# A change to a kernel

A Trainium2 kernel in Tile. Each change is traced through the code before it is run; then its result is given, and at the end why.

## The reference

~~~python
import numpy as np
import jax
import jax.numpy as jnp
def _softmax(x, axis=-1):
    return jax.nn.softmax(x, axis=axis)
def _gelu(x):
    return jax.nn.gelu(x, approximate=True)
def _silu(x):
    return jax.nn.silu(x)
def _sigmoid(x):
    return jax.nn.sigmoid(x)
def _layernorm(x, axis=-1, eps=1e-05):
    m = jnp.mean(x, axis=axis, keepdims=True)
    v = jnp.var(x, axis=axis, keepdims=True)
    return (x - m) / jnp.sqrt(v + eps)
def _scatter_add(tgt, idx, src, axis=0):
    return tgt.at[idx].add(src)
def _segment_sum(src, seg, n):
    return jax.ops.segment_sum(src, seg, n)
kernel_name = 'mk_sandwich_d1_jaxref_r4_4b1031'
def setup_inputs(seed: int=0):
    np.random.seed(seed)
    _w = jnp.asarray
    def _L0_attn_setup():
        import jax, jax.numpy as jnp
        import numpy as np
        EPS = 1e-05
        key = jax.random.key(seed)
        ks = jax.random.split(key, 6)
        B, T, H = (4, 512, 512)
        scale = 2 ** (-2.5) * (6.0 / (H + H)) ** 0.5
        return {'hidden_states': jax.random.normal(ks[0], (B, T, H), dtype=jnp.float32), 'Wi': jax.random.normal(ks[1], (H, H), dtype=jnp.float32) * scale, 'Wf': jax.random.normal(ks[2], (H, H), dtype=jnp.float32) * scale, 'Wg': jax.random.normal(ks[3], (H, H), dtype=jnp.float32) * scale, 'Wo': jax.random.normal(ks[4], (H, H), dtype=jnp.float32) * scale, 'gnorm_w': jnp.ones((H,), dtype=jnp.float32)}
    _L0_attn_in = _L0_attn_setup()
    def _L0_ffn_setup():
        import jax, jax.numpy as jnp
        import numpy as np
        B, S, D, H = (4, 512, 512, 2048)
        def fwht(x):
            orig_shape = x.shape
            n = orig_shape[-1]
            x = x.reshape(-1, n)
            h = 1
            while h < n:
                xb = x.reshape(-1, n // (2 * h), 2, h)
                a = xb[:, :, 0, :]
                b = xb[:, :, 1, :]
                x = jnp.stack([a + b, a - b], axis=2).reshape(-1, n)
                h *= 2
            scale = jnp.asarray(1.0 / np.sqrt(n), dtype=x.dtype)
            return (x * scale).reshape(orig_shape)
        key = jax.random.key(seed)
        kx, k1, k2, k3 = jax.random.split(key, 4)
        x = jax.random.normal(kx, (B, S, D), dtype=jnp.float32)
        W1 = jax.random.normal(k1, (H, D), dtype=jnp.float32) * (1.0 / np.sqrt(D))
        W2 = jax.random.normal(k2, (D, H), dtype=jnp.float32) * (1.0 / np.sqrt(H))
        W3 = jax.random.normal(k3, (H, D), dtype=jnp.float32) * (1.0 / np.sqrt(D))
        return {'x': x, 'W1': W1, 'W2': W2, 'W3': W3}
    _L0_ffn_in = _L0_ffn_setup()
    _d = {'L0_attn_hidden_states': _L0_attn_in['hidden_states'], 'L0_attn_Wi': _L0_attn_in['Wi'], 'L0_attn_Wf': _L0_attn_in['Wf'], 'L0_attn_Wg': _L0_attn_in['Wg'], 'L0_attn_Wo': _L0_attn_in['Wo'], 'L0_attn_gnorm_w': _L0_attn_in['gnorm_w'], 'L0_ffn_W1': _L0_ffn_in['W1'], 'L0_ffn_W2': _L0_ffn_in['W2'], 'L0_ffn_W3': _L0_ffn_in['W3']}
    _x0 = _d['L0_attn_hidden_states']
    _d['L0_attn_hidden_states'] = jax.random.normal(jax.random.fold_in(jax.random.key(seed), 1), (4, 512, 512), dtype=_x0.dtype)
    del _x0
    return _d
def reference(L0_attn_hidden_states, L0_attn_Wi, L0_attn_Wf, L0_attn_Wg, L0_attn_Wo, L0_attn_gnorm_w, L0_ffn_W1, L0_ffn_W2, L0_ffn_W3):
    def _L0_attn_ref(hidden_states, Wi, Wf, Wg, Wo, gnorm_w):
        import jax, jax.numpy as jnp
        import numpy as np
        EPS = 1e-05
        i = jnp.einsum('bth,dh->btd', hidden_states, Wi)
        f = jnp.einsum('bth,dh->btd', hidden_states, Wf)
        g = jnp.einsum('bth,dh->btd', hidden_states, Wg)
        gate = jax.nn.sigmoid(f)
        v = jax.nn.silu(i) * (1.0 - gate)
        def combine(c1, c2):
            a1, b1 = c1
            a2, b2 = c2
            return (a1 * a2, a2 * b1 + b2)
        _, o = jax.lax.associative_scan(combine, (gate, v), axis=1)
        rms = o * jax.lax.rsqrt(jnp.mean(o * o, axis=-1, keepdims=True) + EPS)
        o = rms * gnorm_w * g * jax.nn.sigmoid(g)
        return jnp.einsum('btd,hd->bth', o, Wo)
    def _L0_ffn_ref(x, W1, W2, W3):
        import jax, jax.numpy as jnp
        import numpy as np
        B, S, D, H = (4, 512, 512, 2048)
        def fwht(x):
            orig_shape = x.shape
            n = orig_shape[-1]
            x = x.reshape(-1, n)
            h = 1
            while h < n:
                xb = x.reshape(-1, n // (2 * h), 2, h)
                a = xb[:, :, 0, :]
                b = xb[:, :, 1, :]
                x = jnp.stack([a + b, a - b], axis=2).reshape(-1, n)
                h *= 2
            scale = jnp.asarray(1.0 / np.sqrt(n), dtype=x.dtype)
            return (x * scale).reshape(orig_shape)
        up_gate = jnp.einsum('bsd,hd->bsh', x, W1)
        up_lin = jnp.einsum('bsd,hd->bsh', x, W3)
        hidden = jax.nn.silu(up_gate) * up_lin
        hidden = fwht(hidden)
        out = jnp.einsum('bsh,dh->bsd', hidden, W2)
        return out
    x = L0_attn_hidden_states
    x = x + _layernorm(_L0_attn_ref(_layernorm(x, axis=-1), L0_attn_Wi, L0_attn_Wf, L0_attn_Wg, L0_attn_Wo, L0_attn_gnorm_w), axis=-1)
    x = x + _layernorm(_L0_ffn_ref(_layernorm(x, axis=-1), L0_ffn_W1, L0_ffn_W2, L0_ffn_W3), axis=-1)
    return x
_drawn_inputs = setup_inputs
def setup_inputs(seed=0):
    import zlib
    import numpy as np
    out = dict(_drawn_inputs(seed))
    spreads = {'L0_attn_gnorm_w': (1.0, 0.2)}
    factors = {}
    for name, (base, spread) in spreads.items():
        noise = np.random.default_rng([zlib.crc32(name.encode()), seed]).standard_normal(out[name].shape)
        drawn = base * np.exp(spread * noise) if base else spread * noise
        out[name] = jnp.asarray(drawn.astype(out[name].dtype))
    for name, factor in factors.items():
        out[name] = (out[name] * factor).astype(out[name].dtype)
    return out
~~~

## The kernel

This version passes the check below.

~~~python
from collections import deque
from contextlib import ExitStack
from functools import partial
import concourse.bass as bass
import concourse.tile as tile
from concourse import mybir
from concourse.bass import ts
from concourse.masks import make_identity
from concourse._compat import with_exitstack
F32 = mybir.dt.float32
AF = mybir.ActivationFunctionType
ALU = mybir.AluOpType
P = 128
EPS = 1e-5
A11, A12, A21, A22, S1, S2, S4 = range(7)
S3 = A21
B11, B21, B22, B12, T1, T2, T4 = range(7)
T3 = B12
W2 = 0, 4, 5, 3, 6, 2, 1
ORDER = (
    ("P1", A11, B11, "X", True),
    ("P2", A12, B21, "Y", True),
    ("P6", S2, T2, "X", False),
    ("P5", S1, T1, "Z", True),
    ("P7", S3, T3, "X", False),
    ("P3", S4, B22, "Z", False),
    ("P4", A22, T4, "X", False),
)
@with_exitstack
def kernel_body(
    ctx: ExitStack,
    tc: tile.TileContext,
    x: bass.AP,
    wi: bass.AP,
    wf: bass.AP,
    wg: bass.AP,
    wo: bass.AP,
    gnorm: bass.AP,
    w1: bass.AP,
    w2: bass.AP,
    w3: bass.AP,
    had: bass.AP,
    out: bass.AP,
):
    nc = tc.nc
    B, T, D = x.shape
    FF = w1.shape[1]
    NT = T // P
    ND = D // P
    NF = FF // P
    NJ = NF // 2
    NU = NF // 2
    NS = 2
    H = T // 2
    URGENT, SOON = 400, 200
    assert B == 4 and T == 512 and D == 512
    const = ctx.enter_context(tc.tile_pool(name="const", bufs=1))
    xpool = ctx.enter_context(tc.tile_pool(name="x", bufs=3))
    stream = ctx.enter_context(tc.tile_pool(name="stream", bufs=5))
    stream2 = ctx.enter_context(tc.tile_pool(name="stream2", bufs=4))
    work = ctx.enter_context(tc.tile_pool(name="work", bufs=1))
    small = ctx.enter_context(tc.tile_pool(name="small", bufs=2))
    psum = ctx.enter_context(tc.tile_pool(name="psum", bufs=8, space=bass.MemoryType.PSUM))
    scratch = ctx.enter_context(
        tc.tile_pool(name="scratch", bufs=1, space=bass.MemoryType.DRAM)
    )
    ctx.enter_context(
        tc.manual_schedule(engines={mybir.EngineType.PE, mybir.EngineType.SP})
    )
    def bank(name):
        return psum.tile([P, 2, H], F32, tag="ps", name=name)
    fill = deque()
    def slot():
        if fill:
            make = fill.popleft()
            if make is not None:
                make()
    beside = {}
    acts = deque()
    scaled = deque()
    sums = deque()
    pace = {}
    FULL, SLOW, NONE = (
        {"P2": a, "P7": b, "P3": c}
        for a, b, c in ((1, 1, 3), (0, 1, 1), (0, 0, 0))
    )
    pace.update(FULL)
    def run(products, dense):
        pieces = {0: 1, 2: 1, 3: 1, 5: 1, 6: 1} if dense else {0: 1, 3: 2}
        for k, make in enumerate(products):
            make()
            for _ in range(min(pieces.get(k, 0), len(acts))):
                with behind("copy"):
                    acts.popleft()()
            for other in beside.pop(k, ()):
                other()
            if dense or k in (1, 3, 5, 6):
                slot()
    def flush():
        while fill:
            slot()
    xs = {}
    def load_x(b):
        xs[b] = xpool.tile([P, NT, D], F32, tag="x", name=f"x_{b}")
        for i in range(NT):
            eng = nc.scalar if b == 0 else nc.sync
            last = eng.dma_start(out=xs[b][:, i, :], in_=x[b, ts(i, P), :])
        return last
    saved = {}
    def combine_left(t, eng, steps=(0, 1)):
        if 0 in steps:
            eng.tensor_add(t[:, S1], t[:, A21], t[:, A22])
            eng.tensor_sub(t[:, S2], t[:, S1], t[:, A11])
        if 1 not in steps:
            return
        eng.tensor_sub(t[:, S3], t[:, A11], t[:, A21])
        return eng.tensor_sub(t[:, S4], t[:, A12], t[:, S2])
    def combine_right(t, eng):
        eng.tensor_sub(t[:, T1], t[:, B12], t[:, B11])
        read["T2"] = eng.tensor_sub(t[:, T2], t[:, B22], t[:, T1])
        eng.tensor_sub(t[:, T3], t[:, B22], t[:, B12])
        eng.tensor_sub(t[:, T4], t[:, B21], t[:, T2])
    def kept(key, t):
        name = "_".join(map(str, key))
        saved[key] = scratch.tile([P, 7, H], F32, tag=name, name=f"s_{name}")
        nc.gpsimd.dma_start(out=saved[key], in_=t)
    def stream_tile(key, b, pool=stream):
        return pool.tile([P, 7, H], F32, tag="w", name="_".join(map(str, (*key, b))))
    def again(key, b, pool=stream):
        t = stream_tile(key, b, pool)
        nc.sync.dma_start(out=t, in_=saved[key])
        return t
    def weight(src, name, m, b):
        key = name, m
        if key in saved:
            return again(key, b).rearrange("p s (c f) -> p s c f", c=2)
        t = stream_tile(key, b)
        half = src.shape[1] // 2
        for h in range(2):
            cols = slice(h * half + m * P, h * half + (m + 1) * P)
            nc.sync.dma_start(
                out=t[:, 2 * h : 2 * h + 2].rearrange("p k (c f) -> p (k c) f", c=2),
                in_=src[:, cols].rearrange("(p c) f -> p c f", p=P),
            )
        uncombined.append((key, t))
        return t.rearrange("p s (c f) -> p s c f", c=2)
    uncombined = []
    def combine_weights(n=None, steps=(0, 1)):
        for _ in range(len(uncombined) if n is None else n):
            key, t = uncombined.pop(0)
            read["combined"] = combine_left(t, nc.vector, steps)
            if 1 in steps:
                kept(key, t)
            else:
                uncombined.append((key, t))
    attn_w, ffn_w = {}, {}
    def load_attn_w(b, u):
        if u < 2:
            attn_w[b, u] = weight(wi, "wi", u, b), weight(wf, "wf", u, b)
        else:
            attn_w[b, u] = weight(wg, "wg", 0, b), weight(wg, "wg", 1, b)
    def load_ffn_w(b, m):
        ffn_w[b, m] = weight(w1, "w1", m, b), weight(w3, "w3", m, b)
    h_sb = const.tile([P, P], F32, tag="had", name="had")
    nc.sync.dma_start(out=h_sb, in_=had)
    gn_sb = const.tile([P, ND], F32, tag="gn", name="gn")
    def load_constants():
        nc.gpsimd.dma_start(out=gn_sb, in_=gnorm.rearrange("(c p) -> p c", p=P))
    ident = const.tile([P, P], F32, tag="ident", name="ident")
    make_identity(nc, ident)
    half_t = const.tile([P, 1], F32, tag="half", name="half")
    nc.vector.memset(half_t, 0.5)
    unused_t = const.tile([P, 1], F32, tag="unused", name="unused")
    power_t = const.tile([P, NT], F32, tag="power", name="power")
    nc.vector.memset(power_t, -0.5)
    ones_t = const.tile([P, 1], F32, tag="ones", name="ones")
    nc.vector.memset(ones_t, 1.0)
    read = {}
    def behind(what):
        return tc.issue_after(read[what].ins)
    def inverse_root(mv, eps, name):
        n = mv.shape[1]
        r = small.tile([P, n], F32, tag="rs", name=f"rs_{name}", bufs=8)
        if isinstance(eps, float):
            read["rs"] = nc.vector.tensor_scalar(r, mv[:, :, 1], eps, None, ALU.add)
        else:
            nc.vector.tensor_add(r, mv[:, :, 1], eps)
        read["power"] = nc.gpsimd.tensor_tensor(r, r, power_t[:, 0:n], ALU.pow)
        return r
    xns, xnd = {}, {}
    ON_TENSOR = ("a", 0), ("a", 1)
    def normalize_tiles(b, name, i0, n, later=False):
        if (name, b) not in xns:
            xns[name, b] = work.tile(
                [P, NT, D], F32, tag="wide", name=f"xn_{name}_{b}", bufs=3
            )
        t = xns[name, b]
        st = small.tile([P, n, 6], F32, tag=f"st{n}", name=f"st_{name}_{b}_{i0}")
        mv = small.tile([P, n, 2], F32, tag=f"mv{n}", name=f"mv_{name}_{b}_{i0}")
        for k in range(n):
            nc.vector.bn_stats(st[:, k, :], xs[b][:, i0 + k, :])
            nc.vector.bn_aggr(mv[:, k, :], st[:, k, :])
        r = inverse_root(mv, EPS, f"{name}_{b}_{i0}")
        nb = small.tile([P, n], F32, tag="nb", name=f"nb_{name}_{b}_{i0}", bufs=8)
        def bias():
            read["nb"] = nc.vector.scalar_tensor_tensor(
                nb, mv[:, :, 0], -1.0, r, ALU.mult, ALU.mult
            )
        if later != "bias":
            bias()
        def apply(tiles=range(n)):
            if later == "bias":
                bias()
            for k in tiles:
                x_t, to = xs[b][:, i0 + k, :], t[:, i0 + k, :]
                if (name, b) not in ON_TENSOR:
                    x_t = x_t.rearrange("p (i a c) -> p i c a", c=ND, a=32)
                    to = to.rearrange("p (i c a) -> p i c a", c=ND, a=32)
                read["xn"] = nc.scalar.activation(
                    to, x_t, AF.Identity, bias=nb[:, k : k + 1], scale=r[:, k : k + 1]
                )
            if (name, b) not in ON_TENSOR:
                if (name, b) not in xnd:
                    xnd[name, b] = scratch.tile(
                        [NT, P, D], F32, tag=f"xn_{name}_{b}", name=f"xnd_{name}_{b}"
                    )
                if tiles[-1] == n - 1:
                    nc.gpsimd.dma_start(
                        out=xnd[name, b][i0 : i0 + n].rearrange("t p d -> p t d"),
                        in_=t[:, i0 : i0 + n, :],
                    )
        if later:
            return apply
        apply()
    def normalize_first():
        for i in range(NT):
            with ExitStack() as order:
                if i:
                    order.enter_context(behind("rs" if i == 1 else "nb"))
                apply = normalize_tiles(0, "a", i, 1, "bias")
                if i == NT - 1:
                    return apply
                apply()
            read["xn", i] = read["xn"]
    class OutputNorm:
        def __init__(self, b, y, eps, name):
            self.b, self.y, self.eps, self.name = b, y, eps, name
            self.st = small.tile([P, NT, 2, 6], F32, tag="sto", name=f"st_{name}_{b}")
            self.mv = small.tile([P, NT, 2], F32, tag="mvo", name=f"mv_{name}_{b}")
        def quarter(self, i, j, tiles=(0, 1)):
            for t in tiles:
                nc.vector.bn_stats(
                    self.st[:, 2 * i + t, j, :], self.y[:, i, t, ts(j, H)]
                )
        def half(self, i, then, at_once=False):
            b, mv = self.b, self.mv[:, 2 * i : 2 * i + 2]
            eps = self.eps if isinstance(self.eps, float) else self.eps[b][:, 2 * i : 2 * i + 2]
            name = f"{self.name}_{b}_{i}"
            with tc.high_priority(offset=SOON * i):
                for t in range(2):
                    nc.vector.bn_aggr(mv[:, t, :], self.st[:, 2 * i + t])
                r = inverse_root(mv, eps, name)
                nm = small.tile([P, 2], F32, tag="nb", name=f"nm_{name}", bufs=8)
                self.last = nc.vector.tensor_scalar(nm, mv[:, :, 0], -1.0, None, ALU.mult)
            def residual(t):
                x_t = xs[b][:, 2 * i + t, :]
                nc.vector.scalar_tensor_tensor(
                    x_t, self.y[:, i, t, :], r[:, t : t + 1], x_t, ALU.mult, ALU.add
                )
            def piece(t):
                y_t = self.y[:, i, t, :]
                nc.scalar.activation(y_t, y_t, AF.Identity, bias=nm[:, t : t + 1])
                if at_once and t == 0:
                    return
                for k in range(2) if at_once else (t,):
                    then(partial(residual, k), k)
            for t in range(2):
                if at_once:
                    with tc.high_priority(offset=SOON * i):
                        piece(t)
                else:
                    acts.append(partial(piece, t))
    xts = {}
    def transposes(b, name):
        xn = xns.pop((name, b))
        xt = work.tile([P, 7, 2, H], F32, tag="xt", name=f"xt_{name}_{b}", bufs=2)
        xts[name, b] = xt
        pt = []
        def make(h):
            if h == 0:
                pt.extend(bank(f"pt_{name}_{b}_{c}") for c in range(ND))
            for i in range(2 * h, 2 * h + 2):
                for c in range(ND):
                    nc.tensor.transpose(pt[c][:, h, ts(i % 2, P)], xn[:, i, c::ND], ident)
            with tc.high_priority(offset=URGENT):
                for c in range(ND):
                    to = xt[:, (B11, B12)[h] if c < 2 else (B21, B22)[h], c % 2, :]
                    if c % 2 and (h == 0 or (name, b) == ("a", 0)):
                        read["first"] = nc.scalar.copy(to, pt[c][:, h, :])
                    else:
                        read["xt"] = nc.vector.tensor_copy(to, pt[c][:, h, :])
                if h:
                    combine_right(xt, nc.vector)
        return [partial(make, h) for h in range(2)]
    folds = {}
    def load_fold(b, name, tag="wide"):
        G = T // 64
        if tag == "ht":
            t = [
                work.tile([P, G, P], F32, tag=tag, name=f"fold_{name}_{b}_{h}", bufs=4)
                for h in range(2)
            ]
        else:
            both = work.tile([P, 2, G, P], F32, tag=tag, name=f"fold_{name}_{b}", bufs=3)
            t = [both[:, h] for h in range(2)]
        folds[name, b] = t
        rows = xnd[name, b].rearrange("t p d -> (t p) d")
        for h in range(2):
            for i in range(4):
                nc.sync.dma_start(
                    out=t[h][ts(i, 32)],
                    in_=rows[ts(h, H), ts(i, P)].rearrange("(g q) k -> q g k", q=32),
                )
    def transpose_fold(b, name):
        fold = folds.pop((name, b))
        xt = work.tile([P, 7, 2, H], F32, tag="xt", name=f"xt_{name}_{b}", bufs=2)
        xts[name, b] = xt
        def make(h):
            if h == 2:
                combine_right(xt, nc.vector)
                return
            for c in range(ND):
                to = xt[:, (B11, B12)[h] if c < 2 else (B21, B22)[h], c % 2]
                nc.vector.transpose(
                    to.rearrange("p (g q) -> p g q", q=32), fold[h][:, :, ts(c, 32)]
                )
        return [partial(make, h) for h in range(3)]
    def seven(name, multiply, quarter, done=None, add=False, by_tile=False):
        ps = {}
        def make(what, a, bb, which, first):
            if first:
                ps[which] = bank(f"{which}_{name}")
            multiply(ps[which], a, bb, first)
            split = by_tile and what == "P4"
            q = {"P1": (0, 0), "P5": (1, 1), "P6": (0, 1), "P2": (0, 0), "P7": (1, 1),
                 "P3": (0, 1), "P4": (1, 0)}[what]
            to = quarter(*q)
            with tc.high_priority(offset=URGENT):
                if split:
                    for t in range(2):
                        nc.vector.tensor_add(to[:, t], ps[which][:, t], to[:, t])
                        done(*q, t)
                elif what in ("P2", "P7", "P3") or add:
                    read[what] = nc.vector.tensor_add(to, ps[which], to)
                else:
                    read["copy"] = nc.scalar.copy(to, ps[which])
            if what in ("P2", "P7", "P3", "P4") and done is not None and not split:
                done(*q)
            if what in ("P2", "P7", "P3") and not by_tile:
                while scaled and scaled[0][0] == 0:
                    acts.append(scaled.popleft()[1])
                for entry in scaled:
                    entry[0] -= 1
                for _ in range(min(pace[what], len(sums))):
                    with tc.issue_after(read[what].ins):
                        sums.popleft()()
        return [partial(make, *step) for step in ORDER]
    def project(ws, xt, name, after, dense=False):
        d = work.tile([P, 2, 2, T], F32, tag="d", name=f"d_{name}", bufs=2)
        def multiply(ps, a, bb, first):
            for n, w in enumerate(ws):
                for c in range(2):
                    nc.tensor.matmul(
                        ps[:, n, :], w[:, a, c, :], xt[:, bb, c, :],
                        start=first and n == 0 and c == 0, stop=c == 1,
                        skip_group_check=True,
                    )
        def done(i, j):
            if (i, j) == (1, 0):
                after(d)
        run(seven(name, multiply, lambda i, j: d[:, :, i, ts(j, H)], done), dense)
    def into_left(t, a, b2, c=None):
        to = t[:, 0:4] if c is None else t[:, 0:4, c]
        nc.vector.tensor_mul(
            to.rearrange("p (t k) f -> p k t f", t=2),
            a.rearrange("p k (t f) -> p k t f", t=2),
            b2.rearrange("p k (t f) -> p k t f", t=2),
        )
    os_, ogs, ves = {}, {}, {}
    def attn_unit(b, u, dense=False):
        def gates(d):
            v, gate = d[:, 0], d[:, 1]
            nc.scalar.activation(gate, gate, AF.Tanh, scale=0.5)
            nc.scalar.activation(v, v, AF.Silu)
            nc.vector.scalar_tensor_tensor(v, gate, 1.0, v, ALU.subtract, ALU.mult)
            nc.scalar.activation(gate, gate, AF.Identity, bias=half_t, scale=0.5)
            if u == 0:
                os_[b] = work.tile([P, 2, 2, T], F32, tag="o", name=f"o_{b}")
            def scan(h):
                nc.vector.tensor_tensor_scan(
                    os_[b][:, u, h, :], gate[:, h, :], v[:, h, :], 0.0, ALU.mult, ALU.add
                )
            def second():
                with behind("P7"), tc.high_priority(offset=URGENT):
                    scan(1)
            scan(0)
            beside.setdefault(4, []).append(second)
        def output_gate(d):
            o = os_[b]
            og = work.tile([P, 7, 2, H], F32, tag="og", name=f"og_{b}")
            for m in range(2):
                nc.scalar.activation(d[:, m], d[:, m], AF.Silu)
                with tc.high_priority(offset=SOON if b == 1 else 0):
                    into_left(og, o[:, m], d[:, m], m)
            with tc.high_priority(offset=SOON if b == 1 else 0):
                combine_left(og, nc.vector)
            ogs[b] = og
            def square(m):
                nc.scalar.activation(o[:, m], o[:, m], AF.Square)
                if m:
                    nc.vector.tensor_add(o[:, 0], o[:, 0], o[:, 1])
                    nc.vector.tensor_add(o[:, 0, 0], o[:, 0, 0], o[:, 0, 1])
            acts.insert(1, partial(square, 1))
            acts.appendleft(partial(square, 0))
        project(
            attn_w.pop((b, u)), xts["a", b], f"a_{b}_{u}", gates if u < 2 else output_gate,
            dense,
        )
    def squares(b):
        o = os_.pop(b)
        ss = psum.tile([P, NT], F32, tag="ps", name=f"ss_{b}")
        for i in range(NT):
            nc.tensor.matmul(
                ss[:, i : i + 1], o[:, 0, 0, ts(i, P)], ones_t, start=True, stop=True
            )
        ves[b] = small.tile([P, NT], F32, tag="ve", name=f"ve_{b}")
        nc.vector.tensor_scalar(ves[b], ss, EPS / D, 4 * EPS * EPS, ALU.mult, ALU.add)
    wo_t = {}
    def attn_out(b):
        y = {}
        w = wo_t[0] if b < 3 else [again(("wo", c), b, stream2) for c in range(2)]
        def multiply(ps, a, bb, first):
            og = ogs[b]
            if not y:
                y[0] = work.tile([P, 2, 2, D], F32, tag="wide", name=f"y_{b}", bufs=3)
            for t in range(2):
                for c in range(2):
                    nc.tensor.matmul(
                        ps[:, t, :], og[:, a, c, ts(t, P)], w[c][:, bb, :],
                        start=first and t == 0 and c == 0, stop=c == 1,
                        skip_group_check=True,
                    )
        def done(i, j):
            with tc.high_priority(offset=SOON):
                if (i, j) == (0, 0):
                    y[1] = OutputNorm(b, y[0], ves, "y")
                sums.append(partial(y[1].quarter, i, j))
                def norm(residual, t):
                    sums.append(residual)
                    if t == 0:
                        return
                    def scales():
                        apply = normalize_tiles(b, "f", 2 * i, 2, True)
                        scaled.extend([1, partial(apply, range(t, t + 1))] for t in range(2))
                    sums.append(scales)
                if j == 1 - i:
                    sums.append(partial(y[1].half, i, norm))
        steps = seven(f"y_{b}", multiply, lambda i, j: y[0][:, i, :, ts(j, H)], done)
        return steps[:4] + [partial(squares, b)] + steps[4:]
    hts, outs = {}, {}
    def ffn_unit(b, m, dense=False):
        def hidden(d):
            nc.scalar.activation(d[:, 0], d[:, 0], AF.Silu)
            ht = work.tile([P, 7, H], F32, tag="ht", name=f"ht_{b}_{m}", bufs=4)
            into_left(ht, d[:, 0], d[:, 1])
            combine_left(ht, nc.vector)
            hts[b, m] = ht
        project(ffn_w.pop((b, m)), xts["f", b], f"f_{b}_{m}", hidden, dense)
    down_w = {}
    def load_down_w(b, part):
        for m in range(part * NS, (part + 1) * NS):
            down_w[b, m] = again(("w2", m), b, stream2)
    def ffn_out(b, part):
        ms = range(part * NS, (part + 1) * NS)
        w = {m: down_w.pop((b, m)) for m in ms}
        def multiply(ps, a, bb, first):
            if b not in outs:
                outs[b] = work.tile([P, 2, 2, D], F32, tag="wide", name=f"f_{b}", bufs=3)
            for t in range(2):
                for m in ms:
                    nc.tensor.matmul(
                        ps[:, t, :], hts[b, m][:, a, ts(t, P)], w[m][:, W2[bb], :],
                        start=first and t == 0 and m == ms[0], stop=m == ms[-1],
                        skip_group_check=True,
                    )
        norm = {}
        end = b == B - 1 and ms[-1] == NU - 1
        held = []
        def done(i, j, tile=None):
            if not norm:
                norm[0] = OutputNorm(b, outs[b], EPS, "f")
            def store(residual, t):
                if not end:
                    sums.append(residual)
                    if t:
                        sums.append(partial(stores, range(2 * i, 2 * i + 2)))
                    return
                held.append(residual)
                if len(held) == NT:
                    with tc.issue_after(norm[0].last.ins):
                        for make in held:
                            make()
                    stores(range(NT))
            def stores(tiles):
                for t in tiles:
                    if b < B - 1:
                        eng = nc.gpsimd
                    else:
                        eng = nc.scalar if t == NT - 2 else nc.sync
                    eng.dma_start(out=out[b, ts(t, P), :], in_=xs[b][:, t, :])
            if not end:
                sums.append(partial(norm[0].quarter, i, j))
                if j == 1 - i:
                    sums.append(partial(norm[0].half, i, store))
                return
            with tc.high_priority(offset=SOON * i):
                norm[0].quarter(i, j, (0, 1) if tile is None else (tile,))
            if j == 1 - i and tile != 0:
                norm[0].half(i, store, True)
        return seven(
            f"po_{b}_{part}", multiply, lambda i, j: outs[b][:, i, :, ts(j, H)],
            done if ms[-1] == NU - 1 else None, add=part > 0, by_tile=end,
        )
    def load_wo():
        w = [stream_tile(("wo", c), 0, stream2) for c in range(2)]
        for c in range(2):
            for k, blocks in enumerate(((B11, B12), (B21, B22))):
                row = (2 * k + c) * P
                nc.sync.dma_start(
                    out=w[c][:, blocks[0] : blocks[1] + 1 : blocks[1] - blocks[0]],
                    in_=wo[row : row + P].rearrange("p (n f) -> p n f", n=2),
                )
        return w
    def scale_wo(w, c):
        for k, blocks in enumerate(((B11, B12), (B21, B22))):
            t = w[c][:, blocks[0] : blocks[1] + 1 : blocks[1] - blocks[0]]
            g = gn_sb[:, 2 * k + c : 2 * k + c + 1]
            nc.scalar.activation(t, t, AF.Identity, scale=g)
    def combine_wo(w):
        for c in range(2):
            combine_right(w[c], nc.vector)
            kept(("wo", c), w[c])
    w2_h = scratch.tile([P, NF, D], F32, tag="w2h", name="w2_h")
    w2_rows = w2.rearrange("(r p) f -> p r f", p=P)
    w2_quarters = w2.rearrange("(r u l) f -> l r u f", u=2, l=P // 2)
    HALVES = 2
    w2_p = []
    def chunks(j):
        r = NU * (j // 4) + j // 2 % 2 + 4 * (j % 2)
        return slice(r, r + 3, 2)
    def load_w2(pieces):
        for j in pieces:
            if j in (4, 5):
                t = stream2.tile([P, 3, D], F32, tag="w", name=f"w2p_{j}")
            else:
                t = work.tile([P, 3, D], F32, tag="ht", name=f"w2p_{j}", bufs=4)
            if j >= HALVES:
                for b, r in enumerate((chunks(j).start, chunks(j).start + 2)):
                    nc.sync.dma_start(
                        out=t[ts(b, P // 2), 0:2, :], in_=w2_quarters[:, r, :, :]
                    )
            else:
                rows = w2_rows[:, chunks(j), :]
                for k in ((0, 1), (1, 2)) if j == 0 else ((0, 2),):
                    nc.sync.dma_start(
                        out=t[:, k[0] : k[1], :], in_=rows[:, k[0] : k[1], :]
                    )
            w2_p.append(t)
    def transform_high(j, k):
        p = psum.tile([P, D], F32, tag="ps", name=f"h_{j}_{k}")
        t = w2_p[j]
        nc.tensor.matmul(p, h_sb, t[:, k, :], start=True, stop=True)
        nc.scalar.mul(t[:, k, :], p, 1.0 / FF**0.5)
    def butterfly_u(j):
        t = w2_p[j]
        nc.vector.tensor_add(t[:, 2], t[:, 0], t[:, 1])
        nc.vector.tensor_sub(t[:, 0], t[:, 0], t[:, 1])
    def transform_quarters(j):
        ps = [psum.tile([P, D], F32, tag="ps", name=f"h_{j}_{b}") for b in range(2)]
        t, Q = w2_p[j], P // 2
        for b, u in ((0, 0), (1, 1), (0, 1), (1, 0)):
            nc.tensor.matmul(
                ps[b][ts(u, Q)], h_sb[ts(b, Q), 0:Q], t[ts(b, Q), 0 if u else 2, :],
                start=True, stop=True,
            )
        for b in range(2):
            nc.scalar.mul(t[:, b, :], ps[b], 1.0 / FF**0.5)
    def butterfly_a(g):
        x, y = w2_p[2 * g], w2_p[2 * g + 1]
        nc.vector.tensor_add(x[:, 2], x[:, 0], y[:, 0])
        nc.vector.tensor_sub(y[:, 0], x[:, 0], y[:, 0])
        nc.vector.tensor_add(x[:, 0], x[:, 1], y[:, 1])
        nc.vector.tensor_sub(y[:, 1], x[:, 1], y[:, 1])
    def butterfly_b(g):
        x, y = w2_p[2 * g], w2_p[2 * g + 1]
        nc.vector.tensor_add(x[:, 1], x[:, 2], x[:, 0])
        nc.vector.tensor_sub(x[:, 2], x[:, 2], x[:, 0])
        nc.vector.tensor_sub(y[:, 2], y[:, 0], y[:, 1])
        nc.vector.tensor_add(y[:, 1], y[:, 0], y[:, 1])
        for k, t in enumerate((x, y)):
            nc.gpsimd.dma_start(out=w2_h[:, chunks(2 * g + k), :], in_=t[:, 1:3])
    low_w = {}
    def load_low(p):
        ms = range(p * NS, (p + 1) * NS)
        if p == 1:
            pair = work.tile([P, NS, 7, H], F32, tag="og", name="w2_23")
            tiles = [pair[:, k] for k in range(NS)]
        else:
            tiles = [stream_tile(("w2", m), 0, stream2) for m in ms]
        for n, k in ((1, 4), (0, 0)):
            for m, t in zip(ms, tiles):
                nc.sync.dma_start(
                    out=t[:, k : k + 2].rearrange("p k f -> p (k f)"),
                    in_=w2_h[:, n * NU + m, :],
                )
        for m, t in zip(ms, tiles):
            down_w[0, m] = low_w[m] = t
    def low_pair(p):
        x, y = (low_w[m] for m in range(p * NS, (p + 1) * NS))
        for k, to in ((4, 2), (0, 4)):
            nc.vector.tensor_add(x[:, to : to + 2], x[:, k : k + 2], y[:, k : k + 2])
            nc.vector.tensor_sub(y[:, to : to + 2], x[:, k : k + 2], y[:, k : k + 2])
    def low_tile(m):
        t = low_w[m]
        nc.vector.tensor_add(t[:, W2[B11]], t[:, 4], t[:, 2])
        nc.vector.tensor_sub(t[:, 4:6], t[:, 4:6], t[:, 2:4])
        nc.vector.scalar_tensor_tensor(
            t[:, W2[T2]], t[:, 3], -2.0, t[:, W2[B11]], ALU.mult, ALU.add
        )
        nc.scalar.mul(t[:, W2[T3]], t[:, 3], -2.0)
        nc.vector.tensor_sub(t[:, W2[T4]], t[:, W2[B21]], t[:, W2[T2]])
        nc.vector.tensor_sub(t[:, W2[T1]], t[:, W2[B22]], t[:, W2[T2]])
        kept(("w2", m), t)
    def low_step(k, what, make, at):
        def step():
            with behind(what):
                make(at)
        beside.setdefault(k, []).append(step)
    def warm_up():
        p = psum.tile([P, P], F32, tag="ps", name="warm")
        for _ in range(12):
            nc.tensor.matmul(p, ident, ident, start=True, stop=True)
    def high(j0, j1):
        return [partial(transform_high, j, k) for j in range(j0, j1) for k in range(2)]
    quarters = [partial(transform_quarters, j) for j in range(HALVES, NJ)]
    load_w2(range(0, 1))
    with tc.issue_after(load_x(0).ins):
        nc.scalar.activation(unused_t, half_t, AF.Silu)
    load_w2(range(1, 2))
    load_attn_w(0, 0)
    load_attn_w(0, 1)
    load_x(1)
    load_w2(range(2, 4))
    load_attn_w(0, 2)
    wo_t[0] = load_wo()
    warm_up()
    with tc.high_priority():
        last_tile = normalize_first()
    first, second = transposes(0, "a")
    with behind(("xn", 1)):
        for make in high(0, 1):
            make()
    with behind(("xn", 2)):
        first()
    with tc.high_priority(), behind("first"), behind("xt"):
        last_tile()
    with behind("xn"):
        for make in high(1, 2):
            make()
    later = uncombined[2:]
    del uncombined[2:]
    with behind("xt"):
        combine_weights(2, (0,))
    with behind("power"):
        load_constants()
    def second_half():
        second()
        with behind("T2"):
            combine_weights(2, (1,))
        uncombined.extend(later)
    fill.extend([second_half] + [None] * 6)
    attn_unit(0, 0, True)
    with behind("P2"):
        combine_weights(2)
        nc.vector.tensor_scalar(gn_sb, gn_sb, -1.0, None, ALU.mult)
        butterfly_a(0)
        butterfly_b(0)
    with behind("P3"):
        butterfly_u(2)
        butterfly_u(3)
    fill.extend([None] + quarters[:2])
    attn_unit(0, 1)
    with behind("P3"):
        with tc.high_priority(offset=URGENT):
            combine_weights(2)
        with tc.high_priority(offset=SOON):
            apply = [normalize_tiles(1, "a", i, 2, True) for i in (0, 2)]
    load_attn_w(1, 0)
    load_w2(range(4, NJ))
    def behind_copy(*makes):
        with behind("copy"):
            for make in makes:
                make()
    fill.extend(
        [None, partial(behind_copy, *apply)] + transposes(1, "a")
    )
    for k, c in ((0, 0), (2, 1)):
        beside.setdefault(k, []).append(
            partial(behind_copy, partial(scale_wo, wo_t[0], c))
        )
    attn_unit(0, 2)
    load_attn_w(1, 1)
    load_x(2)
    def beside_copies(b, places):
        with behind("P7"):
            late = [normalize_tiles(b, "a", i, 2, True) for i in (0, 2)]
        for t, place in enumerate(places):
            yield place, partial(behind_copy, partial(late[t // 2], range(t % 2, t % 2 + 1)))
    def transpose_beside(b, name, places=((1, "P2"), (4, "P7"), (6, "P3"))):
        def step(make, what):
            with behind(what), tc.high_priority(offset=SOON):
                make()
        for make, (k, what) in zip(transpose_fold(b, name), places):
            beside.setdefault(k, []).append(partial(step, make, what))
    fill.extend([None] * 3 + attn_out(0) + quarters[2:])
    for k, what, make, at in (
        (1, "P2", combine_wo, wo_t[0]),
        (4, "P7", butterfly_a, 1), (5, "P3", butterfly_b, 1),
        (6, "P3", butterfly_u, 4), (6, "P3", butterfly_u, 5),
    ):
        low_step(k, what, make, at)
    attn_unit(1, 0, True)
    for j in (6, 7):
        low_step(1, "P2", butterfly_u, j)
    load_attn_w(1, 2)
    for k, step in beside_copies(2, range(NT)):
        beside.setdefault(k, []).append(step)
    attn_unit(1, 1, True)
    load_fold(2, "a", "ht")
    load_attn_w(2, 0)
    transpose_beside(2, "a")
    pace.update(SLOW)
    attn_unit(1, 2)
    pace.update(FULL)
    pace["P2"] = 0
    load_attn_w(2, 1)
    fill.extend([None] * 3 + attn_out(1))
    for k, what, make, g in (
        (4, "P7", butterfly_a, 2), (5, "P3", butterfly_b, 2), (6, "P3", butterfly_a, 3)
    ):
        low_step(k, what, make, g)
    attn_unit(2, 0, True)
    load_attn_w(2, 2)
    def fold_beside():
        load_fold(0, "f", "ht")
        transpose_beside(0, "f", ((6, "P3"), (7, "P2"), (8, "P7")))
    low_step(1, "P2", butterfly_b, 3)
    beside.setdefault(4, []).append(fold_beside)
    pace.update(FULL)
    attn_unit(2, 1, True)
    load_ffn_w(0, 0)
    load_low(0)
    for k, to in ((7, 1), (8, 4)):
        beside.setdefault(to, []).extend(beside.pop(k))
    pace.update(NONE)
    attn_unit(2, 2)
    pace.update(SLOW)
    with behind("P7"):
        with tc.high_priority(offset=SOON + 100):
            combine_weights(2, (0,))
        with tc.high_priority(offset=SOON):
            combine_weights(2, (1,))
    LOW = {1: (0, "combined", 0), 3: (1, "P2", 2), 5: (2, "P2", 2), 6: (3, "P2", 2)}
    NEXT = (1, "f"), (3, "a"), (3, "f")
    for b in range(B):
        last = b == B - 1
        late = {}
        for m in range(NU):
            if b == 0 and m == 3:
                load_low(1)
            if b == 0 and m == 5:
                load_low(2)
            if m + 1 < NU:
                load_ffn_w(b, m + 1)
            if b == 0 and m == 5:
                load_low(3)
            if b == 0 and m in LOW:
                p, what, k = LOW[m]
                low_step(k, what, low_pair, p)
                for t in range(NS):
                    low_step(k + 1 + t, what, low_tile, NS * p + t)
            if m == 0 and b in (0, 2):
                fill.extend([None] * (4 if b else 2) + attn_out(2 if b == 0 else 3))
            if m and m % NS == 0:
                if last and m == NU - NS:
                    fill.extend([None] * 8)
                fill.extend([None] + ffn_out(b, m // NS - 1))
            if b and m % NS == 1:
                load_down_w(b, m // NS)
            if b == 1 and m == 3:
                load_x(3)
            if b == 1 and m == 4:
                late = dict(beside_copies(3, ((4, 3), (4, 5), (5, 0), (5, 3))))
            for (unit, k), step in late.items():
                if unit == m:
                    beside.setdefault(k, []).append(step)
            if m == 6 and not last:
                load_fold(*NEXT[b])
            if m == NU - 1 and not last:
                transpose_beside(*NEXT[b])
            ffn_unit(b, m)
            pace.update(FULL)
            with behind("P7"), tc.high_priority(offset=SOON):
                combine_weights()
        tail = ffn_out(b, NU // NS - 1)
        if b == 1:
            load_attn_w(3, 0)
            fill.extend([None] + tail)
            for u in range(3):
                if u < 2:
                    load_attn_w(3, u + 1)
                else:
                    load_ffn_w(2, 0)
                    transpose_beside(2, "f")
                if u == 1:
                    load_fold(2, "f", "ht")
                attn_unit(3, u)
        elif not last:
            load_ffn_w(b + 1, 0)
            fill.extend([None] + tail)
        else:
            fill.extend(tail)
            flush()
def kernel(**inputs):
    import numpy as _np
    import concourse.bacc as _bacc
    from concourse.bass_utils import run_bass_kernel_spmd as _run
    had = _np.ones((1, 1), _np.float32)
    while had.shape[0] < P:
        had = _np.block([[had, had], [had, -had]])
    given = {"x": inputs["L0_attn_hidden_states"]}
    for name in ("Wi", "Wf", "Wg", "Wo"):
        given[name] = _np.asarray(inputs[f"L0_attn_{name}"]).T
    given["gnorm"] = inputs["L0_attn_gnorm_w"]
    for name in ("W1", "W2", "W3"):
        given[name] = _np.asarray(inputs[f"L0_ffn_{name}"]).T
    given["had"] = had
    nc = _bacc.Bacc("TRN2", target_bir_lowering=False, num_devices=1)
    arrays, args = {}, []
    for name, a in given.items():
        a = _np.ascontiguousarray(a)
        arrays[f"in_{name}_dram"] = a
        args.append(
            nc.dram_tensor(f"in_{name}_dram", a.shape, mybir.dt.from_np(a.dtype), kind="ExternalInput").ap()
        )
    shape = tuple(inputs["L0_attn_hidden_states"].shape)
    args.append(nc.dram_tensor("out_0_dram", shape, F32, kind="ExternalOutput").ap())
    with tile.TileContext(nc) as tc:
        kernel_body(tc, *args)
    r = _run(nc, [arrays], core_ids=[0])
    return r.results[0]["out_0_dram"]
~~~

## The check

Each version is built for the chip and then run in the instruction-level simulator with its race detector on. The run must end, and the outputs must be finite and agree with the reference within bounds. A version can fail by a data race, a semaphore race, a deadlock, NaN or inf, wrong values, a read of memory that it has not written, or a refusal by the build. The simulator fills memory that was never written with NaN and refuses most reads of bytes that still belong to an earlier tile. Tile gives a tile its slot at its first write; tiles of one tag take their slots in the order in which the code first writes them, while other ready work may be reordered; a deadlock over slots is found when the kernel is built.

## Change 1, to the kernel above

~~~diff
--- before.py
+++ after.py
@@ -732,7 +732,7 @@
                 make()
         for make, (k, what) in zip(transpose_fold(b, name), places):
             beside.setdefault(k, []).append(partial(step, make, what))
-    fill.extend([None] * 3 + attn_out(0) + quarters[2:])
+    fill.extend([None] * 3 + attn_out(0) + quarters[-4:])
     for k, what, make, at in (
         (1, "P2", combine_wo, wo_t[0]),
         (4, "P7", butterfly_a, 1), (5, "P3", butterfly_b, 1),
@@ -742,6 +742,7 @@
     attn_unit(1, 0, True)
     for j in (6, 7):
         low_step(1, "P2", butterfly_u, j)
+    low_step(6, "P3", butterfly_a, 2)
     load_attn_w(1, 2)
     for k, step in beside_copies(2, range(NT)):
         beside.setdefault(k, []).append(step)
@@ -756,7 +757,7 @@
     load_attn_w(2, 1)
     fill.extend([None] * 3 + attn_out(1))
     for k, what, make, g in (
-        (4, "P7", butterfly_a, 2), (5, "P3", butterfly_b, 2), (6, "P3", butterfly_a, 3)
+        (4, "P7", butterfly_b, 2), (5, "P3", butterfly_a, 3), (6, "P3", butterfly_b, 3)
     ):
         low_step(k, what, make, g)
     attn_unit(2, 0, True)
@@ -764,7 +765,6 @@
     def fold_beside():
         load_fold(0, "f", "ht")
         transpose_beside(0, "f", ((6, "P3"), (7, "P2"), (8, "P7")))
-    low_step(1, "P2", butterfly_b, 3)
     beside.setdefault(4, []).append(fold_beside)
     pace.update(FULL)
     attn_unit(2, 1, True)
~~~

### Trace

1. The hunks in order.
   - `quarters[2:]` becomes `quarters[-4:]`: the tail of `fill`.
   - `low_step(6, "P3", butterfly_a, 2)` is added after `attn_unit(1, 0, True)`; it touches `w2_p[4]` and `w2_p[5]` (stream2, tag "w").
   - The triple beside `attn_unit(2, 0, True)` becomes b(2) at k=4, a(3) at 5, b(3) at 6; this touches `w2_p[4..7]` and DRAM `w2_h`.
   - `low_step(1, "P2", butterfly_b, 3)` is removed; it ran in `attn_unit(2, 1, True)`.

2. First hunk. `quarters` is built from `range(HALVES, NJ)`. HALVES is 2 and NJ is NF // 2 = 16 // 2 = 8, so it holds j = 2..7, six entries. `[2:]` and `[-4:]` both give j = 4, 5, 6, 7. The list is unchanged.

3. Second hunk: are quarters 4 and 5 traced before `butterfly_a(2)`?
   - The 7 initial entries of `fill` go in dense unit (0,0). The next 3 go in (0,1), which has slots at k = 1, 3, 5, 6. The next 4 go in (0,2). `fill` is then empty.
   - The extend adds 3 Nones, 8 steps (seven products plus `squares`) and 4 quarters.
   - Dense (1,0) takes 3 Nones and 4 steps. Dense (1,1) takes 4 steps at k=0..3, then quarters 4, 5, 6 at k=4, 5, 6.
   - `run` calls `beside.pop(k, ())` before `slot()`, so at k=6 `butterfly_a(2)` precedes quarter 6 but follows quarters 4 and 5. It needs only those two.

4. Are the quarter inputs ready? `butterfly_u(4)` and `(5)` are at k=6 of (1,0); `(6)` and `(7)` at k=1 of (1,1). Quarter j reads `t[..., 0 if u else 2, :]`, then `nc.scalar.mul(t[:, b, :], ...)` writes blocks 0 and 1. `butterfly_a(2)` reads exactly blocks 0 and 1 of both tiles, and overwrites block 2 of x after the matmul has read it. Tile tracks the RAW and WAR dependencies between PE, ACT and DVE. This closes on the trace order.

5. Could the added step hang? Its edge is `behind("P3")`. P3 is ORDER index 5, so at k=6 `read["P3"]` is the DVE add traced at k=5 in the same unit. That is an earlier instruction on the same engine. Quarter 5's matmuls are on the manually ordered PE before P4 of k=6 and depend only on earlier work; their PSUM tiles are freed by ACT copies that do not depend on the butterfly. No edge points backward.

6. Third hunk, k=4 of (2,0): `butterfly_b(2)` needs x block 2 and block 0, and y blocks 0 and 1, from `butterfly_a(2)`. That was traced in (1,1), two units earlier. Does anything rewrite `w2_p[4]` or `w2_p[5]` in between? Stream2 has four slots: two for wo and two for these pieces. The next tiles of that pool are in `load_low(0)`, traced after (2,1). The data stays in place.

7. `butterfly_a(3)` at k=5 needs quarters 6 and 7. Quarter 6 was at k=6 of (1,1); quarter 7 is the one entry left, and non-dense (1,2) pops it at its k=1 slot. Both precede (2,0). `butterfly_b(3)` at k=6 then follows a(3) by the keys 5 < 6. P7 is index 4 and P3 is index 5, so each named `read` entry exists by its key, on DVE.

8. Removed step: what relied on it? `fold_beside` at k=4 of (2,1) loads two "ht" tiles. The tag has 4 slots: p0–p3, then p6 and p7 reuse the first two, `load_fold(2, "a", "ht")` the next two, and fold 0/f takes fold 2/a's. Those are released after the transposes in (1,2); p6 and p7 are released after the DMAs of `butterfly_b(3)`, now traced in (2,0), earlier than before. The order of first writes in the tag is unchanged and the release comes before the SP load that needs it.

9. `w2_h`: each `butterfly_b(g)` stores `t[:, 1:3]` to `chunks(2 * g + k)`. g=0 and 1 are unchanged and g=2 and 3 both remain once each. The chunk starts for j=4..7 are 8, 12, 9, 13, each covering r and r+2: 8, 10, 12, 14, 9, 11, 13, 15. All 16 rows are covered before `load_low(0)`. Tile orders the gpsimd stores before the SP loads; the Trainium skill's DMA page makes completion semaphores, not queue order, the safeguard here, and Tile generates them.

10. Arithmetic: a and b run once per group in the right sequence, so values are unchanged. No operand shape, partition start or engine changes; no allocation is added.

11. Weighing: the riskiest new access is `butterfly_a(2)` at k=6 of (1,1), only one slot after quarter 5. It closes at `for other in beside.pop(k, ())` with the fill count of step 3. Everything else is the same work traced earlier, after its producers. The forecast is that the version passes.

Verdict before the run: it passes the check (chance of passing: 94 in 100).

### Result

The version passed the check. It also gave the right result on a Trainium2 chip.

## Why change 1 passed

A near version produced NaN or inf:

~~~text
NonfiniteError: xnd_f_0_1029 has 32768 nan elements, 100%
~~~

From that version to this one:

~~~diff
--- before.py
+++ after.py
@@ -733,8 +733,5 @@
         for make, (k, what) in zip(transpose_fold(b, name), places):
             beside.setdefault(k, []).append(partial(step, make, what))
-    y_steps = attn_out(0)
-    fill.extend([None] * 3 + y_steps[:4])
-    fill.extend(quarters[-4:-3] + y_steps[4:6] + quarters[-3:-2] + y_steps[6:])
-    fill.extend(quarters[-2:])
+    fill.extend([None] * 3 + attn_out(0) + quarters[-4:])
     for k, what, make, at in (
         (1, "P2", combine_wo, wo_t[0]),
~~~

The spot that breaks most easily is a margin in the paced queues. `fold_beside`, at k=4 of `attn_unit(2, 1, True)`, loads `xnd["f", 0]`, and the store of that tensor must already be traced. It comes from `attn_out(0)` through `sums`, `scaled` and `acts`.

A hand count of this version: `fill` runs y's P3 and P4 at k=2 and k=3 of (1,1). The second half's `scales` runs at P3 of (2,0), and its last activation and gpsimd store at k=3 of (2,1), one step before the load. The line `[None] * 3 + attn_out(0) + quarters[-4:]` keeps this.

The near version put quarter 4 before `squares` and quarter 5 after y's P7, so P3 and P4 moved to k=4 and k=5. By the same count, `half(1)` waits until P7 of (2,0). The second half's `scales` runs at k=2 of (2,1), after only the first half's activations are queued, so at k=4 only the first half is stored.

The message fits: one `load_fold` DMA reads `rows[ts(h, H), ts(i, P)]`, 256 × 128 = 32768 elements, and 100% NaN is a block never written. The message does not name the half; h=1 is likely. The rule, that a load must be traced after its store, comes from the code; the NaN fill is the checker's.

The trace in hindsight. Steps 2 and 3 decided it: `quarters[2:]` and `quarters[-4:]` are the same four entries, so the order in `fill` is unchanged, and quarters 4 and 5 run before the added `butterfly_a(2)`. Steps 6 to 9 closed the moved butterflies, their slots and all rows of `w2_h`; the result agrees.

The trace did not follow `sums`, `scaled` and `acts`, so it missed the one-step margin between the `xnd_f_0` store and `fold_beside`. That margin stays intact because the first hunk is inert and the moved `low_step` calls do not enter those queues. Step 11 called `butterfly_a(2)` the riskiest access; the near version's run points to the fill order instead.

To carry over. When steps are reordered in a shared `fill` list, count through the paced queues to the store they lead to, and check that it is still traced before the load placed at a fixed step.
